# A change to a kernel

A Trainium2 kernel in raw Bass. Each change is traced through the code before it is run; then its result is given, and at the end why.

## The inputs

From the reference program:

~~~python
kernel_name = 'mk_seq_postln_d1_jaxref_r4_a4c088'
~~~

The reference program's inputs, by name, type and shape:

~~~text
L0_attn_hidden_states: float32 [2, 2048, 256]
L0_attn_w_qkv: float32 [1024, 256]
L0_attn_w_gated: float32 [512, 256]
L0_attn_w_proj: float32 [256, 512]
L0_attn_decay: float32 [8]
L0_ffn_w_gate: float32 [704, 256]
L0_ffn_w_up: float32 [704, 256]
L0_ffn_w_down: float32 [256, 704]
~~~

## The kernel

This version passes the check below. Parts that the changes do not touch are left out, as marked.

~~~python
from contextlib import ExitStack
import numpy as np
import concourse.bass as bass
from concourse import mybir
from concourse.alu_op_type import AluOpType as ALU
F32 = mybir.dt.float32
BF16 = mybir.dt.bfloat16
F32R = mybir.dt.float32r
U32 = mybir.dt.uint32
I32 = mybir.dt.int32
ACT = mybir.ActivationFunctionType
AX = mybir.AxisListType
P = 128
BATCH, SEQ, DM = 2, 2048, 256
QK, VD, HEADS = 256, 512, 8
DQ, DV = QK // HEADS, VD // HEADS
FF = 704
BLOCK = 16
KC = DM // P
CHUNKS = SEQ // P
TILES = BATCH * CHUNKS
PAIRS = QK // 2
GROUPS = 2
PER = HEADS // GROUPS
WIN = 2 * QK + 2 * VD
BANK = 512
GU = 2 * FF
GU_TILES = GU // P
VC = VD // P
FC = -(-FF // P)
F_AT = [min(P * c, FF - P) for c in range(FC)]
F_OLD = FC * P - FF
# ... lines 33 to 42 stand in the diff
PIECES = 2 * (LOOP_TO - LOOP_FROM)
W4 = GU_TILES * DM + KC * FF
PIECE = W4 // PIECES
assert PIECE * PIECES == W4 and PIECE % BLOCK == 0
NORMS = HEADS + 1
# ... lines 48 to 54 stand in the diff
    with ExitStack() as ctx:
        def sb(name, shape, dt=F32):
            return ctx.enter_context(nc.sbuf_tensor(name, shape, dt))
        def psum(name, shape):
            return ctx.enter_context(nc.psum_tensor(name, shape, F32))
        def sem(name):
            return ctx.enter_context(nc.semaphore(name))
        proj = psum("proj", [P, 3, BANK])
        turn = psum("turn", [P, BANK])
        score = psum("score", [P, 2, BANK])
        mixed = psum("mixed", [P, BANK])
        upd_y = psum("upd_y", [P, GROUPS * DV + DM])
# ... lines 67 to 71 left out
        w4 = sb("w4", [P, W4])
# ... lines 73 to 77 left out
        inv_count = sb("inv_count", [P, NORMS])
        shared = sb("shared", [P, 7 * HEADS * P])
        def views(buffer, *shapes):
            parts, at = [], 0
            for shape in shapes:
                size = int(np.prod(shape))
                axes = "abc"[:len(shape)]
                dims = dict(zip(axes, shape))
                flat = buffer[:, at:at + size]
                parts.append(flat if len(shape) == 1 else flat.rearrange(f"p ({' '.join(axes)}) -> p {' '.join(axes)}", **dims))
                at += size
            return parts
# ... lines 90 to 105 left out
        mean = sb("mean", [P, NORMS])
        msum = sb("msum", [P, NORMS])
        mdif = sb("mdif", [P, NORMS])
        m2 = sb("m2", [P, NORMS])
        var = sb("var", [P, NORMS])
        rstd = sb("rstd", [P, NORMS])
        rsq = sb("rsq", [P, NORMS])
        shift = sb("shift", [P, NORMS])
# ... lines 114 to 116 left out
        gatedT_lo = sb("gatedT_lo", [P, VC * P], F32R)
        wproj_hi = sb("wproj_hi", [P, VC, DM], F32R)
# ... lines 119 to 148 stand in the diff
        ld_xf = [sem("ld_xf0"), sem("ld_xf1")]
        ld_xt = [sem("ld_xt0"), sem("ld_xt1")]
        ld_tab = sem("ld_tab")
        stored = [sem("stored0"), sem("stored1")]
        zeroed = sem("zeroed")
        win_hi_ready, win_lo_ready = sem("win_hi_ready"), sem("win_lo_ready")
        pow_step = sem("pow_step")
        x_hi_ready, x_lo_ready = sem("x_hi_ready"), sem("x_lo_ready")
        qk_done, v_done, g_done = sem("qk_done"), sem("v_done"), sem("g_done")
        qk_copied, v_copied, gate_ready = sem("qk_copied"), sem("v_copied"), sem("gate_ready")
        cos_done, sin_done, rot_ready = sem("cos_done"), sem("sin_done"), sem("rot_ready")
        turned, qkT_ready, rowtile_done = sem("turned"), sem("qkT_ready"), sem("rowtile_done")
        scores_done, ret_ready = sem("scores_done"), sem("ret_ready")
# ... lines 162 to 171 left out
        xT_done, xq_hi_ready, xq_lo_ready = sem("xT_done"), sem("xq_hi_ready"), sem("xq_lo_ready")
        gu_done = [sem(f"gu{j}_done") for j in range(3)]
        silu_done = [sem("silu0_done"), sem("silu1_done")]
        h_done = [sem("h0_done"), sem("h1_done")]
        hT_done, hT_hi_ready, hT_lo_ready, z_done = sem("hT_done"), sem("hT_hi_ready"), sem("hT_lo_ready"), sem("z_done")
        resid2_done, stats2_done, pair_step = sem("resid2_done"), sem("stats2_done"), sem("pair_step")
        pair_ready, out_ready, xq_ready = sem("pair_ready"), sem("out_ready"), sem("xq_ready")
# ... lines 179 to 192 left out
        over_blocks = lambda t: t.rearrange("p (b e) -> p b e", e=BLOCK)
        spread = lambda t: t.unsqueeze(2).to_broadcast([P, t.shape[1], BLOCK])
        def need(eng, s, value):
            if not (isinstance(value, int) and value <= 0):
                eng.wait_ge(s, value)
# ... lines 198 to 217 left out
        def valid(n):
            return not isinstance(n, int) or 0 <= n < TILES
# ... lines 220 to 287 left out
        def _(act):
            for j in range(WIN // BANK):
                cols = slice(BANK * j, BANK * (j + 1))
                act.dma_start(raw[:, :, cols], w_in.rearrange("(c p) n -> p c n", p=P)[:, :, cols]).then_inc(ld_win[j], 16)
            def split_x(n, b):
                act.wait_ge(ld_xf[b], loads(n, b))
                need(act, g_done, n - 1)
                act.activation(x_hi[:, b], xf[:, b], ACT.Copy).then_inc(x_hi_ready, 1)
            def copy_gatedT(n):
# ... lines 297 to 299 left out
                act.activation(gatedT_hi[:], turn[:], ACT.Copy)
                act.activation(gatedT[:], turn[:], ACT.Copy).then_inc(gatedT_ready, 1)
            def copy_last_gatedT(n):
                act.wait_ge(gated_turned, n + 1)
                act.wait_ge(y_done, n)
                act.activation(gatedT_hi[:], turn[:], ACT.Copy).then_inc(gatedT_ready, 1)
            def copy_qk(n):
                act.wait_ge(qk_done, n + 1)
# ... lines 308 to 316 stand in the diff
                need(act, qd_ready, n)
                act.activation(qkT[:].rearrange("p c t -> p (c t)"), turn[:], ACT.Copy).then_inc(qkT_ready, 1)
            def copy_v(n, b):
                act.wait_ge(v_done, n + 1)
                need(act, upd_done, n - 1)
                act.activation(vs[:, b], proj[:, 1], ACT.Copy).then_inc(v_copied, 1)
# ... lines 323 to 326 left out
            def normalise_heads(n):
                act.wait_ge(joint_ready, n + 1)
                need(act, gated_ready, n)
                for k in range(HEADS):
                    cols = slice(DV * k, DV * (k + 1))
                    last = act.activation(normed[:, cols], mixed[:, cols], ACT.Identity, bias=shift[:, k:k + 1], scale=rstd[:, k:k + 1])
                last.then_inc(normed_done, 1)
            def scale_state(n, b):
# ... lines 335 to 338 left out
                for g in range(GROUPS):
                    last = act.activation(state_s[:, g], state[:, b, g], ACT.Identity, scale=dq[:, g, P - 1:P])
# ... lines 341 to 344 left out
            def place_state(n, b):
                act.wait_ge(state_summed, n + 1)
                act.wait_ge(out_done, n + 1)
                for j in range(PER):
                    rows = slice(DQ * j, DQ * (j + 1))
                    last = act.activation(state_bd[rows, b, :, DV * j:DV * (j + 1)], state[rows, b], ACT.Copy)
                last.then_inc(state_placed, 1)
            def body(n, b, piece):
# ... lines 353 to 367 left out
                    norm_x1(n - 3, 1 - b)
                if carried(n):
# ... lines 370 to 381 stand in the diff
                for group in weights(n, 1):
                    turn_weights(group)
# ... lines 384 to 386 left out
            for j in range(WIN // BANK):
                cols = slice(BANK * j, BANK * (j + 1))
                act.wait_ge(ld_win[j], 16)
                act.activation(win_hi[:, :, cols], raw[:, :, cols], ACT.Copy).then_inc(win_hi_ready, 1)
            split_x(1, 1)
            def turn_weights(group):
                act.wait_ge(w_turned, group + 1)
                if group < len(GU_GROUPS):
                    c, r, m = GU_GROUPS[group]
                    act.activation(wgu_hi[:, c, P * r:P * (r + m)], proj[:, group % 3, 0:P * m], ACT.Copy).then_inc(w_hi_ready, 1)
                    return
                c = 2 * (group - len(GU_GROUPS))
                src = proj[:, group % 3]
                old = DM if c + 2 == FC else BANK
                act.activation(wdown_hi[:, c:c + 2].rearrange("p c n -> p (c n)")[:, 0:old], src[:, 0:old], ACT.Copy).then_inc(w_hi_ready, 1)
                if old < BANK:
                    act.activation(wdown_hi[F_OLD:P, c + 1], src[F_OLD:P, old:BANK], ACT.Copy).then_inc(w_hi_ready, 1)
            def split_xq(n, b):
# ... lines 405 to 412 stand in the diff
                cols = (0, BANK) if part == 0 else (BANK, FF)
                act.activation(silu[:, cols[0]:cols[1]], proj[:, part, 0:cols[1] - cols[0]], ACT.Silu).then_inc(silu_done[part], 1)
            def split_h(n, b):
                act.wait_ge(hT_done, n + 1)
                need(act, z_done, n - 1)
                act.activation(hT_hi[:, b, 0:BANK], score[:, 0], ACT.Copy)
                act.activation(hT_hi[:, b, BANK:], score[:, 1, 0:FC * P - BANK], ACT.Copy).then_inc(hT_hi_ready, 1)
            def norm_out(n, b):
                act.wait_ge(pair_ready, n + 4 - b)
                need(act, stored[b], loads(n, b) - 16)
                act.activation(y_out[:, b], resid2_of(n, b), ACT.Identity, bias=pair["shift"][:, b:b + 1], scale=pair["rstd"][:, b:b + 1]).then_inc(out_ready, 1)
            def norm_last_x1(n, b):
                act.wait_ge(pair_ready, 2)
                act.activation(x1[:, n], resid[:, b], ACT.Identity, bias=pair["shift"][:, b:b + 1], scale=pair["rstd"][:, b:b + 1]).then_inc(x1_ready, 1)
            def ffn_body(n, b):
                if valid(n):
# ... lines 429 to 442 stand in the diff
                if isinstance(n, int) and n == LAST_PAIR:
                    for tile in (TILES - 2, TILES - 1):
                        norm_last_x1(tile, tile % 2)
            def finish(n):
                if n == 0:
                    copy_gatedT(TILES - 2)
# ... lines 449 to 459 stand in the diff
            dve.memset(powers[:], 0.0).then_inc(zeroed, 1)
            dve.memset(state[:], 0.0).then_inc(zeroed, 1)
            dve.memset(state_bd[:], 0.0).then_inc(zeroed, 1)
            dve.memset(stats[:], 1.0).then_inc(zeroed, 1)
            dve.memset(inv_count[:, 0:HEADS], 1.0 / DV).then_inc(zeroed, 1)
            dve.memset(inv_count[:, HEADS:NORMS], 1.0 / DM).then_inc(zeroed, 1)
# ... lines 466 to 469 left out
            m, steps = 1, 2
            while m < P:
                dve.wait_ge(pow_step, steps)
                dve.tensor_scalar(powers[:, P + 1 + m:P + 1 + 2 * m], powers[:, P + 1:P + 1 + m], powers[:, P + m:P + m + 1],
                                  None, ALU.mult).then_inc(pow_step, 1)
                m, steps = 2 * m, steps + 1
# ... lines 476 to 514 left out
            def mean_sums(st, t, step):
                dve.tensor_tensor(t["msum"][:], st[:, :, 1], st[:, :, 4], ALU.add)
                dve.tensor_tensor(t["mdif"][:], st[:, :, 1], st[:, :, 4], ALU.subtract)
                dve.tensor_tensor(t["m2"][:], st[:, :, 2], st[:, :, 5], ALU.add).then_inc(step, 1)
            def mean_parts(counts, t, step, done):
                dve.wait_ge(step, done + 1)
                dve.tensor_scalar(t["mean"][:], t["msum"][:], 0.5, None, ALU.mult)
                dve.scalar_tensor_tensor(t["rsq"][:], t["mdif"][:], 0.25, t["mdif"][:], ALU.mult, ALU.mult)
                dve.tensor_tensor(t["m2"][:], t["m2"][:], counts, ALU.mult).then_inc(step, 1)
            def variance(t, step, done):
                dve.wait_ge(step, done + 2)
                dve.scalar_tensor_tensor(t["var"][:], t["rsq"][:], EPS, t["m2"][:], ALU.add, ALU.add).then_inc(step, 1)
            def guess_shift(t, step, done):
                dve.wait_ge(step, done + 3)
                dve.tensor_scalar(t["rstd"][:].bitcast(U32), t["var"][:].bitcast(U32), 1, None, ALU.logical_shift_right).then_inc(step, 1)
            def guess(t, step, done):
                dve.wait_ge(step, done + 4)
                dve.tensor_scalar(t["rstd"][:].bitcast(I32), t["rstd"][:].bitcast(I32), -1.0, float(RSQRT_GUESS), ALU.mult, ALU.add).then_inc(step, 1)
            def newton_square(k, t, step, done):
                dve.wait_ge(step, done + 3 * k + 5)
                dve.tensor_tensor(t["rsq"][:], t["rstd"][:], t["rstd"][:], ALU.mult).then_inc(step, 1)
            def newton_product(k, t, step, done):
                dve.wait_ge(step, done + 3 * k + 6)
                dve.scalar_tensor_tensor(t["rsq"][:], t["rsq"][:], -0.5, t["var"][:], ALU.mult, ALU.mult).then_inc(step, 1)
            def newton_update(k, t, step, done):
                dve.wait_ge(step, done + 3 * k + 7)
                dve.scalar_tensor_tensor(t["rstd"][:], t["rsq"][:], 1.5, t["rstd"][:], ALU.add, ALU.mult).then_inc(step, 1)
            def newton(k, t, step, done):
                newton_square(k, t, step, done)
                newton_product(k, t, step, done)
                newton_update(k, t, step, done)
            joint = {"msum": msum, "mdif": mdif, "m2": m2, "mean": mean, "var": var, "rstd": rstd, "rsq": rsq}
# ... lines 547 to 551 left out
            def joint_shift(n):
                dve.wait_ge(joint_step, NORM_STEPS * (n + 1))
                dve.scalar_tensor_tensor(shift[:], mean[:], -1.0, rstd[:], ALU.mult, ALU.mult).then_inc(joint_ready, 1)
            def block_max(q, src, n):
                dve.tensor_reduce(q["amax"][:], over_blocks(src), AX.X, ALU.max, apply_absolute_value=True).then_inc(q["step"], 1)
# ... lines 557 to 573 stand in the diff
                t = (joint, joint_step, NORM_STEPS * (n - 1))
                if heads:
                    head_stats(n - 1)
                    joint_free(n - 1)
                    mean_sums(stats, joint, joint_step)
                    mean_parts(inv_count[:], *t)
                    variance(*t)
                if x:
                    block_scale(x_fp4, n - 4, x_scales[:, n - 4])
                if heads:
# ... lines 584 to 590 stand in the diff
                    joint_shift(n - 1)
                if carried(n - 1):
# ... lines 593 to 596 left out
                if x:
                    block_unit(x_fp4, x1[:, n - 4], n - 4, b)
                if valid(n):
# ... lines 600 to 607 stand in the diff
                    dve.wait_ge(x1_ready, n - 2)
                if valid(n - 2) and valid(n):
# ... lines 610 to 624 stand in the diff
                if isinstance(n, int) and n == 2 * LOOP_FROM - 1:
                    dve.wait_ge(ld_w4, 32)
# ... lines 627 to 630 left out
            for j in range(WIN // BANK):
                cols = slice(BANK * j, BANK * (j + 1))
                dve.wait_ge(win_hi_ready, j + 1)
                dve.tensor_tensor(win_lo[:, :, cols], raw[:, :, cols], win_hi[:, :, cols].bitcast(F32), ALU.subtract).then_inc(win_lo_ready, 1)
            def turn_weights(group):
                dve.wait_ge(w_hi_ready, group + 1 + (group == W_GROUPS - 1))
                if group < len(GU_GROUPS):
                    c, r, m = GU_GROUPS[group]
                    cols = slice(P * r, P * (r + m))
# ... lines 640 to 643 left out
                src = proj[:, group % 3]
                old = DM if c + 2 == FC else BANK
                flat = lambda t: t[:, c:c + 2].rearrange("p c n -> p (c n)")[:, 0:old]
                last = dve.tensor_tensor(flat(wdown_lo), src[:, 0:old], flat(wdown_hi).bitcast(F32), ALU.subtract)
                if old < BANK:
                    dve.tensor_tensor(wdown_lo[F_OLD:P, c + 1], src[F_OLD:P, old:BANK], wdown_hi[F_OLD:P, c + 1].bitcast(F32), ALU.subtract)
                    for part in (wdown_hi, wdown_lo):
                        last = dve.memset(part[0:F_OLD, c + 1].bitcast(F32), 0.0)
# ... lines 652 to 656 left out
            def split_h1(n, b):
                dve.tensor_tensor(hT_lo[:, b, BANK:], score[:, 1, 0:FC * P - BANK], hT_hi[:, b, BANK:].bitcast(F32),
                                  ALU.subtract).then_inc(hT_lo_ready, 1)
            def add_out(n, b):
# ... lines 661 to 665 left out
                dve.tensor_tensor(resid2_of(n, b), z_of(n), x1[:, n], ALU.add).then_inc(resid2_done, 1)
            def out_stats(n, b):
                dve.wait_ge(resid2_done, n + 1)
                dve.bn_stats(stats2[:, b], resid2_of(n, b)).then_inc(stats2_done, 1)
# ... lines 670 to 697 stand in the diff
                need(dve, h_fp4["step"], FP4_STEPS * n)
                dve.tensor_tensor(h[:, 0:U1], proj[:, 1, G1:BANK], silu[:, 0:U1], ALU.mult).then_inc(h_done[0], 1)
            def gate_up1(n):
                dve.wait_ge(gu_done[2], n + 1)
                dve.tensor_tensor(h[:, U1:FF], proj[:, 2, 0:FF - U1], silu[:, U1:FF], ALU.mult).then_inc(h_done[1], 1)
            def apply_gate(n, b):
                dve.wait_ge(normed_done, n + 1)
                dve.wait_ge(gate_ready, n + 1)
                dve.tensor_tensor(gated[:, b], normed[:], gate[:, b], ALU.mult).then_inc(gated_ready, 1)
            def split_gated(n):
# ... lines 708 to 717 stand in the diff
            def ffn_body(n, b):
                last_pair = isinstance(n, int) and n == LAST_PAIR
# ... lines 720 to 727 stand in the diff
                elif early and not (isinstance(n, int) and n == TILES + 3):
                    add_out(n - 5, 1 - b)
                if valid(n - 3) and not quant:
# ... lines 731 to 738 stand in the diff
                if last_pair:
                    last_stats(TILES - 1, 1)
                elif norm:
                    out_stats(n - 5, 1 - b)
                if quant:
                    block_scale(h_fp4, n - 1, h_fp4["scale"][:, 1 - b])
                if x is not None:
# ... lines 746 to 758 stand in the diff
                    block_unit(h_fp4, h[:], n - 1, 1 - b)
# ... lines 760 to 798 stand in the diff
                elif n == 1:
                    apply_gate(TILES - 1, (TILES - 1) % 2)
                elif n == 2:
                    add_resid(TILES - 2, 0)
                    round_x1(TILES - 4, 0)
                elif n == 3:
                    last_stats(TILES - 2, 0)
                elif n == 4:
                    round_x1(TILES - 3, 1)
                elif n == 5:
                    round_x1(TILES - 2, 0)
                elif n == 6:
                    round_x1(TILES - 1, 1)
            both_loops(dve, body, ffn_body, finish)
        @block.gpsimd
        def _(pool):
            def rotate_sin(n, b):
# ... lines 816 to 818 left out
                for w in range(2):
                    last = pool.tensor_tensor(qk_sin[:, w], qk[:, w], tab[:, 1, w].unsqueeze(1).to_broadcast([P, 2, PAIRS]), ALU.mult)
                last.then_inc(sin_done, 1)
            def decay_k(n, b):
# ... lines 823 to 825 left out
                for g in range(GROUPS):
                    last = pool.tensor_tensor(kd[:, P * g:P * (g + 1)].rearrange("p (j d) -> p j d", d=DQ),
                                              rot[:, b, QK + P * g:QK + P * (g + 1)].rearrange("p (j d) -> p j d", d=DQ),
                                              weight[:, g].unsqueeze(2).to_broadcast([P, PER, DQ]), ALU.mult)
                last.then_inc(kd_ready, 1)
            def decay_q(n):
# ... lines 832 to 835 left out
                pool.tensor_tensor(qdT[:], qkT[:, 0:GROUPS], dq[:], ALU.mult).then_inc(qd_ready, 1)
            def split_gated(n):
                pool.wait_ge(gatedT_ready, n + 1)
                need(pool, y_done, n)
                pool.tensor_tensor(gatedT_lo[:], gatedT[:], gatedT_hi[:].bitcast(F32), ALU.subtract).then_inc(gatedT_lo_ready, 1)
            def apply_gate(n, b):
                pool.wait_ge(normed_done, n + 1)
# ... lines 843 to 868 stand in the diff
                if in_turn(n - 2):
                    split_gated(n - 2)
# ... lines 871 to 874 left out
                if valid(n - 1):
# ... lines 876 to 905 stand in the diff
            both_loops(pool, body, ffn_body, finish)
        @block.tensor
        def _(pe):
            def accumulate(dst, parts):
                for k, (lhs, rhs) in enumerate(parts):
                    last = pe.matmul(dst, lhs, rhs, start=k == 0, stop=k == len(parts) - 1)
                return last
            def wide(dst, lhs_hi, lhs_lo, rhs_hi, rhs_lo, cols):
                return accumulate(dst, [(lhs[:, c], rhs[:, c, cols]) for lhs, rhs in
                                        ((lhs_hi, rhs_hi), (lhs_hi, rhs_lo), (lhs_lo, rhs_hi)) for c in range(KC)])
            def project(n, b, part, done):
# ... lines 917 to 949 left out
            def mix(n, b):
# ... lines 951 to 957 left out
                for k in range(HEADS):
                    last = pe.matmul(mixed[:, DV * k:DV * (k + 1)], ret[:, slot(k)], vs[:, b, DV * k:DV * (k + 1)],
                                     start=False, stop=k == HEADS - 1, skip_group_check=True)
                last.then_inc(out_done, 1)
            def update(n, b):
# ... lines 963 to 966 left out
                for g in range(GROUPS):
                    for j in range(PER):
                        k = PER * g + j
                        last = pe.matmul(upd[DQ * j:DQ * (j + 1), g], kd[:, DQ * k:DQ * (k + 1)], vs[:, b, DV * k:DV * (k + 1)],
                                         start=True, stop=True)
                last.then_inc(upd_done, 1)
# ... lines 973 to 979 stand in the diff
            def project_out(n):
# ... lines 981 to 987 left out
            def body(n, b, piece):
# ... lines 989 to 1013 left out
            def turn_weights(group):
# ... lines 1015 to 1019 left out
                if group < len(GU_GROUPS):
                    c, r, count = GU_GROUPS[group]
                    for m in range(count):
                        last = pe.transpose(proj[:, group % 3, P * m:P * (m + 1)], w4_gu[:, r + m, P * c:P * (c + 1)], ident[:])
                else:
                    c = 2 * (group - len(GU_GROUPS))
                    for m in range(2):
                        for r in range(KC):
                            last = pe.transpose(proj[:, group % 3, DM * m + P * r:DM * m + P * (r + 1)],
                                                w4_down[:, r, F_AT[c + m]:F_AT[c + m] + P], ident[:])
                last.then_inc(w_turned, 1)
            def gate_up(n, b, j):
                lo, width = GU_COLS[j]
                if j == 0:
                    pe.wait_ge(xq_lo_ready, n + 1)
                    if isinstance(n, int) and n == 0:
                        pe.wait_ge(w_lo_ready, W_GROUPS)
                need(pe, silu_done[0] if j == 0 else h_done[0] if j == 1 else h_done[1], n)
                wide(proj[:, j, 0:width], xq_hi[:, b], xq_lo[:, b], wgu_hi, wgu_lo, slice(lo, lo + width)).then_inc(gu_done[j], 1)
            def turn_h(n, b):
                pe.wait_ge(h_fp4["ready"], n + 1)
                need(pe, hT_lo_ready, n)
                for c in range(FC):
                    last = pe.transpose(score[:, c // 4, P * (c % 4):P * (c % 4 + 1)], hq[:, b, F_AT[c]:F_AT[c] + P], ident[:])
                last.then_inc(hT_done, 1)
            def turn_xq(n, b):
# ... lines 1046 to 1052 stand in the diff
            def down(n, b):
                pe.wait_ge(hT_lo_ready, n + 1)
# ... lines 1055 to 1081 left out
    pair = np.arange(PAIRS, dtype=np.float64)
# ... lines 1083 to 1086 left out
    scale = scale_vec[None, :] ** (pos[:, None].astype(np.float64) / 512.0)
    by = (scale * DQ ** -0.5, 1.0 / scale)
    return np.stack([np.stack([f(angle) * s for s in by], 1) for f in (np.cos, np.sin)], 1).astype(np.float32)
def kernel(L0_attn_hidden_states, L0_attn_w_qkv, L0_attn_w_gated, L0_attn_w_proj, L0_attn_decay,
# ... lines 1091 to 1110 left out
    pow_dram = nc.dram_tensor("pow_dram", (HEADS, P, POW_PITCH), F32, kind="Internal").ap()
# ... lines 1112 to 1115 left out
~~~

## The check

Each version is built for the chip and then run in the instruction-level simulator with its race detector on. The run must end, and the outputs must be finite and agree with the reference within bounds. A version can fail by a data race, a semaphore race, a deadlock, NaN or inf, wrong values, a read of memory that it has not written, or a refusal by the build. The simulator fills memory that was never written with NaN and refuses most reads of bytes that still belong to an earlier tile.

## Change 1, to the kernel above

~~~diff
--- before.py
+++ after.py
@@ -33,10 +33,15 @@
 EPS = 1e-5
 FP4_MAX, SCALE_MIN = 6.0, 1e-12
 TIE_DOWN = 1.0 + 2.0 ** -22
-EXPONENT = 0x7F800000
-ROUNDER_BY, ROUNDER_FROM = 0.75 * 2.0 ** 22, 1.125 * 2.0 ** 22
-FP4_STEPS = 5
+SIZE_BY, SIZE_FROM = 2.0 ** 22, 1.5 * 2.0 ** 22
+FP4_STEPS = 4
 RSQRT_GUESS = 0x5F3759DF
+ROOT_A = (8.0 / 3.0) ** 0.2
+ROOT_GUESS = 0x5F1FFFF9
+ROOT_K = 0.703952253 / ROOT_A
+ROOT_C = 0.703952253 * 2.38924456 / ROOT_A
+ROOT_1 = -(10.0 / 3.0) / ROOT_A ** 2
+ROOT_2 = 5.0 / ROOT_A ** 4
 POW_STEPS = 2 + P.bit_length() - 1
 POW_PITCH = 264
 LOOP_FROM, LOOP_TO = 3, TILES // 2 - 1
@@ -48,7 +53,7 @@
 ZEROED = 6
 LAST_PAIR = 3
 NORM_STEPS = 14
-PAIR_STEPS = 12
+PAIR_STEPS = 10
 def slot(h):
     return 2 * (h % PER) + h // PER
 def retention_ffn(nc, x_tok, x_feat, w_in, w_proj, w_gu, w_down, decay, tables, eye, pow_dram, out):
@@ -119,30 +124,33 @@
         wproj_lo = sb("wproj_lo", [P, VC, DM], F32R)
         resid = sb("resid", [P, 2, DM])
         x1 = sb("x1", [P, TILES, DM])
-        def quantiser(name, cols, bufs, unit=None, rounder=None):
+        def quantiser(name, cols, bufs, unit=None, size=None):
             unit = sb(name + "_unit", [P, bufs, cols]) if unit is None else unit
-            rounder = sb(name + "_rounder", [P, bufs, cols]) if rounder is None else rounder
+            size = sb(name + "_size", [P, bufs, cols], BF16) if size is None else size
             return {"amax": sb(name + "_amax", [P, cols // BLOCK]), "inv": sb(name + "_inv", [P, cols // BLOCK]),
                     "scale": sb(name + "_scale", [P, bufs, cols // BLOCK]),
                     "unit": unit,
-                    "rounder": rounder,
-                    "step": sem(name + "_step"), "rounder_ready": sem(name + "_rounder_ready"),
+                    "size": size,
+                    "step": sem(name + "_step"), "sized": sem(name + "_sized"), "shifted": sem(name + "_shifted"),
                     "rounded": sem(name + "_rounded"), "ready": sem(name + "_ready"), "bufs": bufs}
         w_fp4 = quantiser("w", PIECE, 1)
+        w_steps = sb("w_steps", [P, PIECE], BF16)
         x_fp4 = quantiser("x", DM, 2)
         x_steps = sb("x_steps", [P, TILES, DM], BF16)
         x_scales = sb("x_scales", [P, TILES, DM // BLOCK])
         to_state = 2 * (2 * QK + 3 * VD)
-        silu, h, hq, resid2, y_out, _, h_unit, h_rounder, xqT = views(
-            shared, (FF,), (FF,), (2, FF), (2, DM), (2, DM), (to_state - 4 * FF - 4 * DM,), (2, FF), (2, FF), (DM,))
+        silu, h, hq, resid2, y_out, _, h_unit, h_packed = views(
+            shared, (FF,), (FF,), (2, FF), (2, DM), (2, DM), (to_state - 4 * FF - 4 * DM,), (2, FF), (2, FF))
+        h_steps, h_size = (h_packed[:, k].bitcast(BF16).rearrange("p (b k) -> p b k", k=FF) for k in range(2))
         (hT_hi, wdown_hi), (hT_lo, wdown_lo) = (
             views(w[:].rearrange("p c n -> p (c n)"), (2, FC * P), (FC, DM)) for w in (win_hi, win_lo))
-        h_fp4 = quantiser("h", FF, 2, h_unit, h_rounder)
+        h_fp4 = quantiser("h", FF, 2, h_unit, h_size)
         xq = sb("xq", [P, 2, DM])
         xq_hi = sb("xq_hi", [P, 2, KC, P], F32R)
         xq_lo = sb("xq_lo", [P, 2, KC, P], F32R)
         stats2 = sb("stats2", [P, 2, 6])
-        pair = {k: sb(k + "2", [P, 2]) for k in ("msum", "mdif", "m2", "mean", "var", "rstd", "rsq", "shift")}
+        moments2 = sb("moments2", [P, 2, 2])
+        pair = {k: sb(k + "2", [P, 2]) for k in ("var", "root", "rsq", "fine", "poly", "rstd", "shift")}
         ld_const, ld_proj, ld_w4, ld_decay = (sem(s) for s in ("ld_const", "ld_proj", "ld_w4", "ld_decay"))
         ld_win = [sem(f"ld_win{j}") for j in range(WIN // BANK)]
         pow_saved, ld_mask = sem("pow_saved"), sem("ld_mask")
@@ -308,9 +316,10 @@
                 need(act, cos_done, n)
                 need(act, sin_done, n)
                 act.activation(qk[:].rearrange("p a b j -> p (a b j)"), proj[:, 0], ACT.Copy).then_inc(qk_copied, 1)
-            def make_rounder(q, n, b):
+            def make_size(q, n, b):
                 act.wait_ge(q["step"], FP4_STEPS * (n + 1))
-                act.activation(q["rounder"][:, b], q["rounder"][:, b], ACT.Copy, bias=ROUNDER_FROM, scale=ROUNDER_BY).then_inc(q["rounder_ready"], 1)
+                need(act, q["rounded"], n + 1 - q["bufs"])
+                act.activation(q["size"][:, b], q["unit"][:, b], ACT.Abs, scale=SIZE_BY).then_inc(q["sized"], 1)
             def copy_qkT(n):
                 act.wait_ge(turned, n + 1)
                 need(act, scores_done, n)
@@ -370,12 +379,12 @@
                     scale_state(n, b)
                 if carried(n - 1):
                     place_state(n - 1, 1 - b)
+                if valid(n - 4) and valid(n):
+                    make_size(x_fp4, n - 4, b)
                 if valid(n + 1):
                     open_gate(n + 1, 1 - b)
-                if valid(n - 4):
-                    make_rounder(x_fp4, n - 4, b)
                 if piece is not None:
-                    make_rounder(w_fp4, piece, 0)
+                    make_size(w_fp4, piece, 0)
                 if isinstance(n, int) and n == 0:
                     act.wait_ge(ld_proj, 16)
                     act.activation(wproj_hi[:], wproj, ACT.Copy).then_inc(wproj_hi_ready, 1)
@@ -405,8 +414,7 @@
                 act.wait_ge(xT_done, n + 1)
                 need(act, gu_done[2], n - 1)
                 need(act, xq_lo_ready, n)
-                act.activation(xq_hi[:, b].rearrange("p c t -> p (c t)"), turn[:, 0:DM], ACT.Copy)
-                act.activation(xqT, turn[:, 0:DM], ACT.Copy).then_inc(xq_hi_ready, 1)
+                act.activation(xq_hi[:, b].rearrange("p c t -> p (c t)"), turn[:, 0:DM], ACT.Copy).then_inc(xq_hi_ready, 1)
             def open_ffn(n, part):
                 act.wait_ge(gu_done[part], n + 1)
                 need(act, h_done[1], n)
@@ -429,14 +437,14 @@
                     open_ffn(n, 0)
                 if valid(n + 1):
                     split_xq(n + 1, 1 - b)
+                if valid(n - 1):
+                    make_size(h_fp4, n - 1, 1 - b)
                 if valid(n - 3):
                     split_h(n - 3, 1 - b)
                 if valid(n):
                     open_ffn(n, 1)
                 if isinstance(n, int) and n == 1:
                     copy_last_gatedT(TILES - 1)
-                if valid(n - 1):
-                    make_rounder(h_fp4, n - 1, 1 - b)
                 if valid(n - 5) and b == 0:
                     norm_out(n - 6, 0)
                     norm_out(n - 5, 1)
@@ -449,11 +457,11 @@
                 elif n == 1:
                     normalise_heads(TILES - 1)
                     norm_x1(TILES - 3, (TILES - 3) % 2)
-                    make_rounder(x_fp4, TILES - 4, 0)
+                    make_size(x_fp4, TILES - 4, 0)
                 elif n == 3:
-                    make_rounder(x_fp4, TILES - 3, 1)
+                    make_size(x_fp4, TILES - 3, 1)
                 elif n >= 5:
-                    make_rounder(x_fp4, TILES - 7 + n, (TILES - 7 + n) % 2)
+                    make_size(x_fp4, TILES - 7 + n, (TILES - 7 + n) % 2)
             both_loops(act, body, ffn_body, finish)
         @block.vector
         def _(dve):
@@ -557,17 +565,22 @@
             def block_scale(q, n, scale):
                 need(dve, q["ready"], n + 1 - q["bufs"])
                 dve.wait_ge(q["step"], FP4_STEPS * n + 1)
-                dve.tensor_scalar(scale, q["amax"][:], 1.0 / FP4_MAX, SCALE_MIN, ALU.mult, ALU.max)
-                dve.tensor_scalar(q["inv"][:], q["amax"][:], TIE_DOWN / FP4_MAX, SCALE_MIN * TIE_DOWN, ALU.mult, ALU.max).then_inc(q["step"], 1)
-            def block_inverse(q, n):
+                for dst in (scale, q["inv"][:]) if q is x_fp4 else (scale,):
+                    last = dve.tensor_scalar(dst, q["amax"][:], 1.0 / FP4_MAX, SCALE_MIN, ALU.mult, ALU.max)
+                last.then_inc(q["step"], 1)
+            def block_inverse(q, n, scale):
                 dve.wait_ge(q["step"], FP4_STEPS * n + 2)
-                dve.reciprocal(q["inv"][:], q["inv"][:]).then_inc(q["step"], 1)
+                dve.reciprocal(q["inv"][:], scale).then_inc(q["step"], 1)
             def block_unit(q, src, n, b):
                 dve.wait_ge(q["step"], FP4_STEPS * n + 3)
-                dve.tensor_tensor(over_blocks(q["unit"][:, b]), over_blocks(src), spread(q["inv"][:]), ALU.mult).then_inc(q["step"], 1)
-            def block_exponent(q, n, b):
-                dve.wait_ge(q["step"], FP4_STEPS * n + 4)
-                dve.tensor_scalar(q["rounder"][:, b].bitcast(U32), q["unit"][:, b].bitcast(U32), EXPONENT, None, ALU.bitwise_and).then_inc(q["step"], 1)
+                dve.scalar_tensor_tensor(over_blocks(q["unit"][:, b]), over_blocks(src), -1.0 / TIE_DOWN, spread(q["inv"][:]),
+                                         ALU.mult, ALU.mult).then_inc(q["step"], 1)
+            def block_shift(q, n, b):
+                dve.wait_ge(q["sized"], n + 1)
+                dve.scalar_tensor_tensor(q["unit"][:, b], q["size"][:, b], SIZE_FROM, q["unit"][:, b], ALU.max, ALU.add).then_inc(q["shifted"], 1)
+            def block_round(q, steps, n, b):
+                dve.wait_ge(q["shifted"], n + 1)
+                dve.scalar_tensor_tensor(steps, q["size"][:, b], SIZE_FROM, q["unit"][:, b], ALU.max, ALU.subtract).then_inc(q["rounded"], 1)
             def body(n, b, piece):
                 heads, x, w = valid(n - 1), valid(n - 4), piece is not None
                 w_src = w4[:, bass.ds(piece * PIECE, PIECE)] if w else None
@@ -584,7 +597,7 @@
                     guess_shift(*t)
                     guess(*t)
                 if x:
-                    block_inverse(x_fp4, n - 4)
+                    block_inverse(x_fp4, n - 4, x_fp4["inv"][:])
                 if heads:
                     for k in range(3):
                         newton(k, *t)
@@ -600,8 +613,6 @@
                     decay_scores(n)
                 for group in weights(n, 0):
                     turn_weights(group)
-                if x:
-                    block_exponent(x_fp4, n - 4, b)
                 if w:
                     block_max(w_fp4, w_src, piece)
                 if valid(n - 3) and valid(n):
@@ -610,15 +621,21 @@
                     add_resid(n - 2, b)
                 if w:
                     block_scale(w_fp4, piece, w_fp4["scale"][:, 0])
+                if x and valid(n):
+                    block_shift(x_fp4, n - 4, b)
+                if w:
+                    block_inverse(w_fp4, piece, w_fp4["scale"][:, 0])
+                if x and valid(n):
+                    block_round(x_fp4, x_steps[:, n - 4], n - 4, b)
+                if w:
+                    block_unit(w_fp4, w_src, piece, 0)
                 if valid(n - 3) and valid(n):
                     block_max(x_fp4, x1[:, n - 3], n - 3)
-                if w:
-                    block_inverse(w_fp4, piece)
                 if valid(n - 2) and valid(n):
                     resid_stats(n - 2, b)
                 if w:
-                    block_unit(w_fp4, w_src, piece, 0)
-                    block_exponent(w_fp4, piece, 0)
+                    block_shift(w_fp4, piece, 0)
+                    block_round(w_fp4, w_steps[:], piece, 0)
                 if isinstance(n, int) and n == 0:
                     dve.wait_ge(wproj_hi_ready, 1)
                     dve.tensor_tensor(wproj_lo[:], wproj, wproj_hi[:].bitcast(F32), ALU.subtract).then_inc(wproj_lo_ready, 1)
@@ -670,28 +687,49 @@
             def last_stats(n, b):
                 dve.wait_ge(resid_done, n + 1)
                 dve.bn_stats(stats2[:, b], resid[:, b]).then_inc(stats2_done, 1)
-            def pair_step_of(n):
-                return pair, pair_step, PAIR_STEPS // 2 * (n + 1)
-            carried_by = [1.0]
-            for _ in range(3):
-                carried_by.append(-2.0 * carried_by[-1] ** 3)
-            def pair_product(k, t, step, done):
-                dve.wait_ge(step, done + 2 * k + 5)
+            def pair_moments(n):
                 for b in range(2):
-                    of = slice(b, b + 1)
-                    last = dve.scalar_tensor_tensor(t["rsq"][:, of], t["var"][:, of], t["rstd"][:, of], t["rstd"][:, of], ALU.mult, ALU.mult)
-                last.then_inc(step, 1)
-            def pair_update(k, t, step, done):
-                dve.wait_ge(step, done + 2 * k + 6)
-                dve.scalar_tensor_tensor(t["rstd"][:], t["rsq"][:], -3.0 * carried_by[k] ** 2, t["rstd"][:], ALU.add, ALU.mult).then_inc(
-                    step, 2 if k == 2 else 1)
+                    last = dve.bn_aggr(moments2[:, b], stats2[:, b])
+                last.then_inc(pair_step, 1)
             def pair_free(n):
                 dve.wait_ge(stats2_done, n + 3)
                 need(dve, out_ready, n - 1)
-            def pair_shift(n):
-                dve.wait_ge(pair_step, PAIR_STEPS // 2 * (n + 3))
-                dve.scalar_tensor_tensor(pair["shift"][:], pair["mean"][:], -1.0 / carried_by[3], pair["rstd"][:], ALU.mult, ALU.mult)
-                dve.tensor_scalar(pair["rstd"][:], pair["rstd"][:], 1.0 / carried_by[3], None, ALU.mult).then_inc(pair_ready, 2)
+            def pair_done(n):
+                return PAIR_STEPS // 2 * (n + 1)
+            def pair_var(done):
+                dve.wait_ge(pair_step, done + 1)
+                dve.tensor_scalar(pair["var"][:], moments2[:, :, 1], EPS, None, ALU.add).then_inc(pair_step, 1)
+            def pair_guess(done):
+                dve.wait_ge(pair_step, done + 2)
+                dve.tensor_scalar(pair["root"][:].bitcast(I32), pair["var"][:].bitcast(I32), -0.5, float(ROOT_GUESS), ALU.mult, ALU.add).then_inc(pair_step, 1)
+            def pair_square(done):
+                dve.wait_ge(pair_step, done + 3)
+                dve.tensor_tensor(pair["rsq"][:], pair["root"][:], pair["root"][:], ALU.mult).then_inc(pair_step, 1)
+            def pair_product(done):
+                dve.wait_ge(pair_step, done + 4)
+                dve.scalar_tensor_tensor(pair["rsq"][:], pair["rsq"][:], -ROOT_K, pair["var"][:], ALU.mult, ALU.mult).then_inc(pair_step, 1)
+            def pair_fine(done):
+                dve.wait_ge(pair_step, done + 5)
+                dve.scalar_tensor_tensor(pair["fine"][:], pair["rsq"][:], ROOT_C, pair["root"][:], ALU.add, ALU.mult).then_inc(pair_step, 1)
+            def pair_fine_square(done):
+                dve.wait_ge(pair_step, done + 6)
+                dve.tensor_tensor(pair["rsq"][:], pair["fine"][:], pair["fine"][:], ALU.mult).then_inc(pair_step, 1)
+            def pair_fine_product(done):
+                dve.wait_ge(pair_step, done + 7)
+                dve.tensor_tensor(pair["rsq"][:], pair["rsq"][:], pair["var"][:], ALU.mult).then_inc(pair_step, 1)
+            def pair_poly(done):
+                dve.wait_ge(pair_step, done + 8)
+                dve.scalar_tensor_tensor(pair["poly"][:], pair["rsq"][:], ROOT_1, pair["rsq"][:], ALU.add, ALU.mult).then_inc(pair_step, 1)
+            def pair_root(done):
+                dve.wait_ge(pair_step, done + 9)
+                dve.scalar_tensor_tensor(pair["rstd"][:], pair["poly"][:], ROOT_2, pair["fine"][:], ALU.add, ALU.mult).then_inc(pair_step, 1)
+            def pair_shift(n, done):
+                dve.wait_ge(pair_step, done + 10)
+                dve.scalar_tensor_tensor(pair["shift"][:], moments2[:, :, 0], -1.0, pair["rstd"][:], ALU.mult, ALU.mult).then_inc(pair_ready, 2)
+            def split_xq(n, b):
+                dve.wait_ge(xq_hi_ready, n + 1)
+                dve.tensor_tensor(xq_lo[:, b].rearrange("p c t -> p (c t)"), turn[:, 0:DM],
+                                  xq_hi[:, b].rearrange("p c t -> p (c t)").bitcast(F32), ALU.subtract).then_inc(xq_lo_ready, 1)
             def gate_up0(n):
                 dve.wait_ge(silu_done[1], n + 1)
                 dve.wait_ge(gu_done[1], n + 1)
@@ -708,10 +746,8 @@
                 dve.wait_ge(gatedT_ready, n + 1)
                 dve.tensor_tensor(gatedT_lo[:], turn[:], gatedT_hi[:].bitcast(F32), ALU.subtract).then_inc(gatedT_lo_ready, 1)
             def round_x1(n, b):
-                dve.wait_ge(x_fp4["rounder_ready"], n + 1)
-                dve.tensor_tensor(x_fp4["unit"][:, b], x_fp4["unit"][:, b], x_fp4["rounder"][:, b], ALU.add).then_inc(x_fp4["rounded"], 1)
-                dve.wait_ge(x_fp4["rounded"], n + 1)
-                dve.tensor_tensor(x_steps[:, n], x_fp4["unit"][:, b], x_fp4["rounder"][:, b], ALU.subtract).then_inc(x_fp4["ready"], 1)
+                block_shift(x_fp4, n, b)
+                block_round(x_fp4, x_steps[:, n], n, b)
             def max_x1(n):
                 dve.wait_ge(x1_ready, n + 1)
                 block_max(x_fp4, x1[:, n], n)
@@ -720,8 +756,7 @@
                 out, quant, norm = valid(n - 5), valid(n - 1), last_pair or (valid(n - 5) and b == 0)
                 x = {2: TILES - 3, LAST_PAIR + 1: TILES - 2, LAST_PAIR + 2: TILES - 1}.get(n) if isinstance(n, int) else None
                 pair_end = -1 if last_pair else n - 5
-                if norm:
-                    pair_step_at = pair_step_of(pair_end)
+                done = pair_done(pair_end)
                 early = norm or (out and not quant)
                 if last_pair:
                     add_resid(TILES - 1, 1)
@@ -731,8 +766,8 @@
                     split_h0(n - 3, 1 - b)
                     split_h1(n - 3, 1 - b)
                 if quant:
-                    for done in h_done:
-                        dve.wait_ge(done, n)
+                    for at in h_done:
+                        dve.wait_ge(at, n)
                     block_max(h_fp4, h[:], n - 1)
                 if x is not None:
                     max_x1(x)
@@ -746,13 +781,12 @@
                     block_scale(x_fp4, x, x_scales[:, x])
                 if norm:
                     pair_free(pair_end)
-                    mean_sums(stats2, pair, pair_step)
                 if quant:
-                    block_inverse(h_fp4, n - 1)
+                    block_inverse(h_fp4, n - 1, h_fp4["scale"][:, 1 - b])
                 if x is not None:
-                    block_inverse(x_fp4, x)
+                    block_inverse(x_fp4, x, x_fp4["inv"][:])
                 if norm:
-                    mean_parts(inv_count[:, HEADS:NORMS].to_broadcast([P, 2]), *pair_step_at)
+                    pair_moments(pair_end)
                 if out and not early:
                     add_out(n - 5, 1 - b)
                 if quant:
@@ -760,39 +794,44 @@
                 if x is not None:
                     block_unit(x_fp4, x1[:, x], x, x % 2)
                 if norm:
-                    variance(*pair_step_at)
+                    pair_var(done)
                 elif out:
                     out_stats(n - 5, 1 - b)
-                if quant:
-                    block_exponent(h_fp4, n - 1, 1 - b)
-                if x is not None:
-                    block_exponent(x_fp4, x, x % 2)
                 if norm:
-                    guess_shift(*pair_step_at)
-                    guess(*pair_step_at)
-                    pair_product(0, *pair_step_at)
+                    pair_guess(done)
+                if valid(n + 1):
+                    split_xq(n + 1, 1 - b)
+                if norm:
+                    pair_square(done)
                 if isinstance(n, int) and n == 1:
                     split_gated(TILES - 1)
                 if valid(n):
                     gate_up0(n)
                 if norm:
-                    pair_update(0, *pair_step_at)
+                    pair_product(done)
                 if valid(n):
                     gate_up1(n)
                 if norm:
-                    pair_product(1, *pair_step_at)
+                    pair_fine(done)
+                if quant:
+                    block_shift(h_fp4, n - 1, 1 - b)
+                if norm:
+                    pair_fine_square(done)
+                if quant:
+                    need(dve, h_fp4["ready"], n - 2)
+                    block_round(h_fp4, h_steps[:, 1 - b], n - 1, 1 - b)
                 if valid(n - 3) and quant:
                     split_h0(n - 3, 1 - b)
                 if norm:
-                    pair_update(1, *pair_step_at)
+                    pair_fine_product(done)
                 if valid(n - 3) and quant:
                     split_h1(n - 3, 1 - b)
                 if isinstance(n, int) and n == TILES + 2:
                     add_out(TILES - 2, 0)
                 if norm:
-                    pair_product(2, *pair_step_at)
-                    pair_update(2, *pair_step_at)
-                    pair_shift(pair_end)
+                    pair_poly(done)
+                    pair_root(done)
+                    pair_shift(pair_end, done)
             def finish(n):
                 if n == 0:
                     body(TILES, 0, None)
@@ -843,26 +882,14 @@
                 pool.wait_ge(gate_ready, n + 1)
                 need(pool, gated_turned, n - 1)
                 pool.tensor_tensor(gated[:, b], normed[:], gate[:, b], ALU.mult).then_inc(gated_ready, 1)
-            def round_fp4(q, n, b):
-                pool.wait_ge(q["rounder_ready"], n + 1)
-                pool.tensor_tensor(q["unit"][:, b], q["unit"][:, b], q["rounder"][:, b], ALU.add).then_inc(q["rounded"], 1)
-                pool.wait_ge(q["rounded"], 2 * n + 1)
-                pool.tensor_tensor(q["unit"][:, b], q["unit"][:, b], q["rounder"][:, b], ALU.subtract).then_inc(q["rounded"], 1)
-            def rescale(q, dst, n, b):
-                pool.wait_ge(q["rounded"], 2 * n + 2)
-                pool.tensor_tensor(over_blocks(dst), over_blocks(q["unit"][:, b]), spread(q["scale"][:, b]), ALU.mult).then_inc(q["ready"], 1)
-            def round_x1(n, b):
-                pool.wait_ge(x_fp4["rounder_ready"], n + 1)
-                pool.tensor_tensor(x_fp4["unit"][:, b], x_fp4["unit"][:, b], x_fp4["rounder"][:, b], ALU.add).then_inc(x_fp4["rounded"], 1)
-                pool.wait_ge(x_fp4["rounded"], n + 1)
-                pool.tensor_tensor(x_steps[:, n], x_fp4["unit"][:, b], x_fp4["rounder"][:, b], ALU.subtract).then_inc(x_fp4["ready"], 1)
             def split_x(n, b):
                 pool.wait_ge(x_hi_ready, n + 1)
                 need(pool, g_done, n - 1)
                 pool.tensor_tensor(x_lo[:, b], xf[:, b], x_hi[:, b].bitcast(F32), ALU.subtract).then_inc(x_lo_ready, 1)
-            def round_w4(piece):
-                round_fp4(w_fp4, piece, 0)
-                rescale(w_fp4, w4[:, bass.ds(piece * PIECE, PIECE)], piece, 0)
+            def rescale_w4(piece):
+                pool.wait_ge(w_fp4["rounded"], piece + 1)
+                pool.tensor_tensor(over_blocks(w4[:, bass.ds(piece * PIECE, PIECE)]), over_blocks(w_steps[:]), spread(w_fp4["scale"][:, 0]),
+                                   ALU.mult).then_inc(w_fp4["ready"], 1)
             def body(n, b, piece):
                 if valid(n + 1):
                     rotate_sin(n + 1, 1 - b)
@@ -876,30 +903,23 @@
                     apply_gate(n - 1, 1 - b)
                 if carried(n):
                     decay_k(n, b)
-                if valid(n - 4):
-                    round_x1(n - 4, b)
                 if piece is not None:
-                    round_w4(piece)
+                    rescale_w4(piece)
             split_x(0, 0)
             split_x(1, 1)
             def rescale_x(n, b):
-                pool.wait_ge(x_fp4["ready"], n + 1)
+                pool.wait_ge(x_fp4["rounded"], n + 1)
                 need(pool, xT_done, n - 1)
                 pool.tensor_tensor(over_blocks(xq[:, b]), over_blocks(x_steps[:, n]), spread(x_scales[:, n]), ALU.mult).then_inc(xq_ready, 1)
-            def split_xq(n, b):
-                pool.wait_ge(xq_hi_ready, n + 1)
-                need(pool, gu_done[2], n - 1)
-                pool.tensor_tensor(xq_lo[:, b].rearrange("p c t -> p (c t)"), xqT,
-                                   xq_hi[:, b].rearrange("p c t -> p (c t)").bitcast(F32), ALU.subtract).then_inc(xq_lo_ready, 1)
+            def rescale_h(n, b):
+                need(pool, hT_done, n - 1)
+                pool.wait_ge(h_fp4["rounded"], n + 1)
+                pool.tensor_tensor(over_blocks(hq[:, b]), over_blocks(h_steps[:, b]), spread(h_fp4["scale"][:, b]), ALU.mult).then_inc(h_fp4["ready"], 1)
             def ffn_body(n, b):
                 if valid(n + 2):
                     rescale_x(n + 2, b)
-                if valid(n + 1):
-                    split_xq(n + 1, 1 - b)
                 if valid(n - 1):
-                    round_fp4(h_fp4, n - 1, 1 - b)
-                    need(pool, hT_done, n - 2)
-                    rescale(h_fp4, hq[:, 1 - b], n - 1, 1 - b)
+                    rescale_h(n - 1, 1 - b)
             def finish(n):
                 if n == 0:
                     split_gated(TILES - 2)
@@ -973,7 +993,7 @@
             def turn_gated(n, b):
                 pe.wait_ge(gated_ready, n + 1)
                 if isinstance(n, int) and n >= TILES - 2:
-                    pe.wait_ge(xq_hi_ready, 1 if n == TILES - 2 else 3)
+                    pe.wait_ge(xq_lo_ready, 1 if n == TILES - 2 else 3)
                 for c in range(VC):
                     last = pe.transpose(turn[:, P * c:P * (c + 1)], gated[:, b, P * c:P * (c + 1)], ident[:])
                 last.then_inc(gated_turned, 1)
@@ -1046,7 +1066,7 @@
                 pe.wait_ge(xq_ready, n + 1)
                 if isinstance(n, int) and n in (0, 1, 3):
                     pe.wait_ge(*{0: (qkT_ready, TILES), 1: (gatedT_ready, TILES - 1), 3: (gatedT_lo_ready, TILES)}[n])
-                need(pe, xq_hi_ready, n)
+                need(pe, xq_lo_ready, n)
                 for c in range(KC):
                     last = pe.transpose(turn[:, P * c:P * (c + 1)], xq[:, b, P * c:P * (c + 1)], ident[:])
                 last.then_inc(xT_done, 1)
~~~

### Trace

1. The diff, hunk by hunk.
- Constants: `EXPONENT` and `ROUNDER_*` go, `SIZE_BY`, `SIZE_FROM` and `ROOT_*` come. `FP4_STEPS` goes 5 to 4, `PAIR_STEPS` 12 to 10.
- Quantiser: fp32 `rounder` becomes BF16 `size`. `rounder_ready` becomes `sized` and `shifted`. `w_steps`, `h_packed`, `h_steps`, `h_size` and `moments2` are new; `xqT` goes; the `pair` keys change.
- ACT: `make_size` replaces `make_rounder`. For `x_fp4` it is placed before `open_gate` in `body`, and for `h_fp4` before `split_h` in `ffn_body`. `split_xq` loses its copy to `xqT`.
- DVE: `block_scale`, `block_inverse` and `block_unit` are rewritten. `block_exponent` goes, `block_shift` and `block_round` come, and `body` is reordered.
- DVE: the pair normalisation becomes `bn_aggr` plus nine further steps. `split_xq` moves here, `round_x1` is rewritten, `ffn_body` is reordered.
- Pool: `round_fp4`, `rescale`, `round_x1`, `round_w4` and `split_xq` go. `rescale_w4` and `rescale_h` come. `rescale_x` now waits on `rounded`.
- PE: `turn_gated` and `turn_xq` wait on `xq_lo_ready` instead of `xq_hi_ready`.

2. Sizes. `LOOP_TO` is 32 // 2 - 1 = 15, so `PIECES` = 24. `W4` = 11·256 + 2·704 = 4224, and `PIECE` = 176. The old `w_rounder` took 704 bytes; `w_size` and `w_steps` take 352 each, the same total. `x_size` is 1024 bytes against 2048. In `shared`, `to_state` = 2·(512 + 1536) = 4096; `h_unit` ends at 5504 and `h_packed` at 6912, below 7168. Each `h_packed[:, k]` is 704 words, or 1408 BF16 elements, which is exactly 2 × 704. Space closes.

3. Operand legality. `make_size` is an ACT write of BF16 into SBUF. `block_shift` reads BF16 and fp32 from SBUF. The DVE `split_xq` has one PSUM input, `turn`, and one SBUF input, `xq_hi`; the Trainium skill's PSUM page allows at most one PSUM tensor input for VectorE. `bn_aggr` takes six statistics and writes two values per tile. Nothing illegal shows.

4. Does the new rounding give the FP4 grid? `unit` = -u. The size is 2^22·|u| in BF16, floored at 1.5·2^22. Below |u| = 2 the sum lies in [2^22, 2^23), where an fp32 step is 0.5; for |u| in 2 to 4 the step is 1, and above 4 it is 2. Near 2 and 4 the BF16 size may round up to the binade edge. With u = 2.004 the size is 2^23, 2^23 - u falls on the 0.5 grid, and the result is 2, as wanted. The tie at 5 is pulled down by 1/`TIE_DOWN` to 4. `block_round` computes M - (M - u), which has the right sign. Arithmetic closes.

5. The `step` counts. For tile m of a quantiser: `block_max` makes 4m+1, `block_scale` waits for 4m+1 and makes 4m+2, `block_inverse` waits for that and makes 4m+3, `block_unit` waits for that and makes 4m+4. `make_size` waits `FP4_STEPS * (n + 1)` = 4m+4. For `x_fp4` both destinations are written and only the last increments, so the count holds.

6. The pair counts. `done` = 5·(`pair_end` + 1): 0 for `pair_end` = -1, and 10 for `pair_end` = 1. Moments give done+1, then var, guess, square, product, fine, fine square, fine product, poly and root bring it to done+10, which `pair_shift` waits for. Ten steps per pair agree with `PAIR_STEPS = 10`.

7. The removed blocks carried increments. Which waits belonged to them?
- `rounder_ready`: its waiters went too.
- `xq_lo_ready` on Pool: now incremented by the DVE `split_xq`, once per tile.
- `w_fp4["ready"]`: now from `rescale_w4`.
- `h_fp4["ready"]`: now from `rescale_h`, with waiters in `turn_h`, in `block_scale` and before the DVE `block_round`.
- `x_fp4["ready"]`: both `round_x1` versions ended with `.then_inc(x_fp4["ready"], 1)`. Both increments are removed. The new DVE `round_x1` calls `block_shift` (increments `shifted`) and `block_round` (increments `rounded`). Pool's `rescale_x` increments `xq_ready`, a separate semaphore made by `sem("xq_ready")`.

8. Does anything still wait on `x_fp4["ready"]`? `rescale_x` was moved to `x_fp4["rounded"]`. But `block_scale` keeps, as an unchanged line, `need(dve, q["ready"], n + 1 - q["bufs"])`, and it is still called as `block_scale(x_fp4, n - 4, x_scales[:, n - 4])` in `body`. `bufs` of `x_fp4` is 2. So for tile m the wait is `ready >= m - 1`.

9. By hand, with the increments present in the code.
- `body` n = 4, tile 0: value -1, an integer at most 0, so `need` emits nothing.
- n = 5, tile 1: value 0, nothing.
- n = 6, tile 2: value 1. `LOOP_FROM` = 3 puts n = 6 at the first looped pair; a loop expression is not an `int`, so `need` emits the wait, and an integer 1 would emit it too. DVE waits for `x_fp4["ready"] >= 1`.
- No printed line raises that semaphore. Before the change its count was one per tile, matched exactly by the old `rescale_x` wait `n + 1`, so the two `round_x1` functions were its suppliers. The left-out regions are unchanged by the diff, and an additional unseen increment would have broken that one-per-tile count.
- The count stays 0, and DVE stops for ever.

10. What follows the stop? VectorE is a FIFO queue, so its later work (`block_inverse`, `newton`, `block_unit`) never issues. ACT then waits in `make_size` for `step` 12, Pool in its next consumer, PE behind them. No engine can release DVE.

11. Could another fault come first, during tiles 0 and 1? At n = 4 the chain is `block_unit` (step 4), ACT `make_size` (`sized` 1), `block_shift` (`shifted` 1), `block_round` (`rounded` 1), each with a wait. Tile 1 uses the other slot of `unit` and `size`. `inv` and `amax` are reused only behind `step` waits. `make_size` needs `rounded >= n - 1`, nothing for these two. No earlier race is visible. The weight pieces and the FFN phase come at or after n = 6, behind the block.

12. In `body`, is there a cycle between ACT and DVE over the new order? At n = 4, `make_size` precedes `open_gate` on ACT, and DVE supplies `step` from `block_unit` before it waits on `sized` in `block_shift`. This closes; the orphaned wait is the fault.

13. Weighing: arithmetic, space, step counts and pair counts hold. The orphaned wait on `x_fp4["ready"]` in `block_scale` is reached at tile 2 on every schedule and nothing satisfies it. The forecast is a hang at n = 6, before any output is stored.

Verdict before the run: it deadlocks (chance of passing: 4 in 100).

### Result

The version deadlocked.

~~~text
DeadlockException: Deadlock detected!
simulate(): machine quiescent with 29 timeline(s) still parked — deadlock:
  core 0 I-2663: parked on SemWait { wait: SyncWait { sync_type: semaphore, id: 162, ant_name: Some("normed_done"), wait_mode: sem_ge_reg, wait_value: None, wait_reg: Some("Pool_tmp_2631") }, receive_overhead_ns: 8 }
  core 0 I-3411: parked on SemWait { wait: SyncWait { sync_type: semaphore, id: 156, ant_name: Some("state_summed"), wait_mode: sem_ge_reg, wait_value: None, wait_reg: Some("PE_tmp_3347") }, receive_overhead_ns: 29 }
  core 0 I-4337: parked on SemWait { wait: SyncWait { sync_type: semaphore, id: 170, ant_name: Some("resid_done"), wait_mode: sem_ge_reg, wait_value: None, wait_reg: Some("SP_tmp_107") }, receive_overhead_ns: 0 }
  core 0 I-4351: parked on SemWait { wait: SyncWait { sync_type: semaphore, id: 109, ant_name: Some("x_ready"), wait_mode: sem_ge_reg, wait_value: None, wait_reg: Some("DVE_tmp_1349") }, receive_overhead_ns: 11 }
~~~

## Trying a fix

Steps 8 and 9 found this fault: DVE is parked on `x_ready`, the semaphore of `x_fp4["ready"]`, in `block_scale`; the Pool, PE and SP waits shown follow. The repair supplies the same bound from `x_fp4["rounded"]`, which still counts tiles; `w_fp4` and `h_fp4` keep `ready`.

~~~diff
--- before.py
+++ after.py
@@ -564,5 +564,5 @@
                 dve.tensor_reduce(q["amax"][:], over_blocks(src), AX.X, ALU.max, apply_absolute_value=True).then_inc(q["step"], 1)
             def block_scale(q, n, scale):
-                need(dve, q["ready"], n + 1 - q["bufs"])
+                need(dve, q["rounded"] if q is x_fp4 else q["ready"], n + 1 - q["bufs"])
                 dve.wait_ge(q["step"], FP4_STEPS * n + 1)
                 for dst in (scale, q["inv"][:]) if q is x_fp4 else (scale,):
~~~

`block_round` raises `rounded` once per x tile, and tile m asks for m - 1, so tile m - 2 must be rounded. In `body` that lies two tiles back; for tiles 29, 30 and 31 in the FFN phase, tiles 27, 28 and 29 are rounded earlier. No space or step count changes. The risk is a second fault in the weight or FFN phases, which the run never reached, likely ordering against left-out lines. Chance of passing: 85 in 100.

The patched version passed the check.

The run confirms the retargeted wait for every x tile from tile 2 on; it was not run on a chip. The patch cures the fault and restores the old bound. The `block_round` that it waits for stands earlier in DVE's own queue, so the wait can be met on every trip and takes back no part of the change.

## Why change 1 failed

A wait for a count of 1 or more whose increments are all gone never passes; the rule comes from the code and the message. Before the change, `round_x1`, on Pool in `body` and on DVE in `finish`, raised `ready` with its last read of `unit`, so the wait kept DVE from rewriting that slot too early. The Trainium skill's hang page lists unsatisfiable semaphore waits as a cause, so a chip would hang as well (not run).

The trace in hindsight. The forecast of a deadlock was right. Steps 7, 8 and 9 decided it, and they hold. Step 10's "ACT then waits in `make_size` for `step` 12" rests on left-out lines and is likely false: the message shows Pool parked on `normed_done`, which `normalise_heads` raises after `joint_ready`, and DVE's `joint_shift` stands behind the parked `block_scale`, so ACT likely stopped there. Step 9 also inferred that no left-out line raises the semaphore; the message supports that. The pass of the patched version settles the doubts on arithmetic, space and step counts in the simulator.

To carry over. When a change deletes increments of a semaphore, find each remaining wait on it, including those inside helpers called for several instances, and compute the first trip, if any, at which it demands more than the remaining increments can supply.
